# A change to a kernel

A Trainium2 kernel in raw Bass. Each change is traced through the code before it is run; then its result is given, and at the end why.

## The inputs

From the reference program:

~~~python
kernel_name = 'mk_xattn_seq_d4_seqx_r8_0d7540'
~~~

The reference program's inputs, by name, type and shape:

~~~text
x: float32 [8, 128, 128]
ctx_1024: float32 [8, 128, 128]
mask_BxS2_ff1: float32 [8, 128]
L0_xattn_wq: float32 [128, 128]
L0_xattn_wk: float32 [128, 128]
L0_xattn_wv: float32 [128, 128]
L0_xattn_wo: float32 [128, 128]
L0_xattn_bo: float32 [128]
L0_xattn_ln_gamma: float32 [128]
L0_xattn_ln_beta: float32 [128]
L1_xattn_wq: float32 [128, 1024]
L1_xattn_wk: float32 [128, 1024]
L1_xattn_wv: float32 [128, 1024]
L1_xattn_wo: float32 [1024, 128]
L1_xattn_norm_w: float32 [128]
L2_xattn_qkv_w: float32 [384, 128]
L2_xattn_sa_out_w: float32 [128, 128]
L2_xattn_sa_out_b: float32 [128]
L2_xattn_r_w1: float32 [128, 128]
L2_xattn_r_b1: float32 [128]
L2_xattn_r_w2: float32 [1, 128]
L2_xattn_r_b2: float32 [1]
L2_xattn_ca_in_w: float32 [384, 128]
L2_xattn_ca_in_b: float32 [384]
L2_xattn_ca_out_w: float32 [128, 128]
L2_xattn_ca_out_b: float32 [128]
L2_xattn_ff_w1: float32 [512, 128]
L2_xattn_ff_b1: float32 [512]
L2_xattn_ff_w2: float32 [128, 512]
L2_xattn_ff_b2: float32 [128]
L2_xattn_n1_g: float32 [128]
L2_xattn_n1_b: float32 [128]
L2_xattn_n2_g: float32 [128]
L2_xattn_n2_b: float32 [128]
L2_xattn_n3_g: float32 [128]
L2_xattn_n3_b: float32 [128]
L3_xattn_Wq: float32 [16, 128, 8]
L3_xattn_bq: float32 [16, 8]
L3_xattn_Wk: float32 [16, 128, 8]
L3_xattn_bk: float32 [16, 8]
L3_xattn_Wv: float32 [16, 128, 8]
L3_xattn_bv: float32 [16, 8]
L3_xattn_Wo: float32 [128, 128]
L3_xattn_bo: float32 [128]
L3_xattn_gamma: float32 [128]
L3_xattn_beta: float32 [128]
~~~

## The kernel

This version passes the check below. Parts that the changes do not touch are left out, as marked.

~~~python
from contextlib import ExitStack
import numpy as np
import concourse.bass as bass
from concourse import mybir
P = 128
B = 8
T = B * P
HALF = T // 2
H = 16
E = 8
HD = 64
NT = H * HD // P
FF = 512
BLOCK = 64
# ... lines 15 to 19 left out
AX = mybir.AxisListType
# ... lines 21 to 31 left out
WIDTH = {"a1": 2 * H * HD, "v1": H * HD, "o1": H * HD, "f1": FF, "f2": FF}
# ... lines 33 to 41 left out
def build(nc, xt_d, x_d, ctxt_d, mask_d, wmat_d, wcol_d, wrow_d, out_d):
    ctx = ExitStack()
    with ctx:
        def sb(name, shape, dt=F32):
            return ctx.enter_context(nc.sbuf_tensor(name, shape, dt))
        sems = {}
        def sem(name):
            if name not in sems:
                sems[name] = ctx.enter_context(nc.semaphore(name))
            return sems[name]
        wmat = sb("wmat", [P, N_MAT])
        wcol = sb("wcol", [P, len(COLS)])
        wrow = sb("wrow", [P, len(ROWS) * P])
        x = sb("x", [P, B, P])
        resid = sb("resid", [P, B, P])
        xn = sb("xn", [P, B, P])
        xnT = sb("xnT", [P, T])
        ctxT = sb("ctxT", [P, T])
        pad = xn[:, :, :].rearrange("p b t -> p (b t)")
        stackA = sb("stackA", [P, H * T], BF16)
        stackB = sb("stackB", [P, H * T], BF16)
        region = sb("region", [P, 8832])
        parts = sb("parts", [P, 6, T], BF16)
        rest = sb("rest", [P, 4, HALF])
        probs = sb("probs", [P, 2, T])
        vall = sb("vall", [P, B, P])
        vpad = sb("vpad", [P, 2, 4, SLOT])
        opad = sb("opad", [P, SLOT])
        onorm = sb("onorm", [P, 2, P])
        rsum = sb("rsum", [P, 2, P])
        maxs = sb("maxs", [P, 2, H])
        mres = sb("mres", [P, 2, 2, H])
        mparts = sb("mparts", [P, 2, 3, H], BF16)
        mrow = sb("mrow", [3 * H, 2, P], BF16)
        stats6 = sb("stats6", [P, B, 6])
        stats = sb("stats", [P, B, 2])
        rstd = sb("rstd", [P, B])
        half_ = sb("half_", [P, B])
# ... lines 80 to 86 stand in the diff
        zeros = sb("zeros", [P, T], BF16)
        ones = sb("ones", [P, T], BF16)
        rows = sb("rows", [H, 3, T], BF16)
        stackC = region[:, 0:8192].bitcast(BF16)
        psum = ctx.enter_context(nc.psum_tensor("psum", [P, 8, 512], F32))
        def bank(n, k=1):
            return psum[:, n, :] if k == 1 else psum[:, n:n + k, :].rearrange("p a n -> p (a n)")
        def mat(name):
            return wmat[:, MAT_AT[name][0]:MAT_AT[name][1]]
# ... lines 96 to 98 left out
        def row(name, n=1):
            i = ROWS.index(name)
            return wrow[:, i * P:(i + 1) * P].unsqueeze(1).broadcast_to([P, n, P])
        def tok(ap):
            return ap.rearrange("p (b t) -> p b t", t=P)
        class Layer:
# ... lines 105 to 110 left out
            PER = dict(q_mm=2, k_mm=2, v_mm=2, q_p0=2, q_p1=2, q_p2=2, k_p0=2, k_p1=2, k_p2=2, q_rest=2,
                       k_rest=2, q_stacked0=96, q_stacked1=96, k_stacked0=96, k_stacked1=96, smax_mm=2 * B,
                       max_done=2 * B, msplit=4 * B, mparts=B, mT_mm=B, mT_read=B, mrow_in0=8 * B, mrow_in1=8 * B,
                       s_mm=2 * B, exp_done=2 * B, pv_mm=2 * B, vpad_in=B, v_out=2, rsum=B, onorm=B,
                       z_mm=B, z_read=B, q_kept=0, k_kept=0, rows_done=0)
            def sem(self, what):
                return sem(what)
            def past(self, what):
                return ["L0", "L2", "LC", "L3"].index(self.n) * self.PER[what]
        L0 = Layer("L0", "q0", "k0", "v0", "o0", E ** -0.5, stackB, pad, ctxT, padded=True)
        L2 = Layer("L2", "q2", "k2", "v2", "o2", P ** -0.5, stackB, xnT, xnT, self_attn=True)
        LC = Layer("LC", "qc", "kc", "vc", "oc", E ** -0.5, stackC, ctxT, ctxT, "bq_c", "bk_c", "bv_c")
        L3 = Layer("L3", "q3", "k3", "v3", "o3", E ** -0.5, stackB, ctxT, ctxT, "bq_3", "bk_3", "bv_3")
        def heads(e):
            return [(s, 2 * e + s // 4, s % 4) for s in range(8)]
        def pe_kv(e, L):
            for g in range(2):
                mm = e.matmul(bank(2 + g), mat(L.k), L.k_in[:, g * HALF:(g + 1) * HALF], start=True, stop=True)
                mm.then_inc(L.sem("k_mm"), 1)
            for g in range(2):
                for b in range(4):
                    at = (4 * g + b) * P
                    mm = e.matmul(bank(4 + g)[:, b * P:(b + 1) * P], L.v_in[:, at:at + P], mat(L.v),
                                  start=True, stop=True)
                mm.then_inc(L.sem("v_mm"), 1)
# ... lines 136 to 143 left out
        def act_split(e, L, which):
            name = "qk"[which]
            bias = L.bk if which else L.bq
            for g in range(2):
                e.wait_ge(L.sem(f"{name}_mm"), L.past(f"{name}_mm") + g + 1)
                if L.self_attn:
                    e.wait_ge(L.sem(f"{name}_kept"), L.past(f"{name}_kept") + g + 1)
                    src = masked(which, g)
                else:
                    src = bank((2 if which else 6) + g)
                e.activation(parts[:, 3 * which, g * HALF:(g + 1) * HALF], src, ACT.Identity,
                             bias=col(bias) if bias else 0.0).then_inc(L.sem(f"{name}_p0"), 1)
        def masked(which, g):
            return probs[:, which, g * HALF:(g + 1) * HALF]
        def dve_split(e, L, which):
            name = "qk"[which]
            bias = L.bk if which else L.bq
            for g in range(2):
                if L.self_attn:
# ... lines 163 to 168 left out
                    src = masked(which, g)
                else:
                    src = bank((2 if which else 6) + g)
# ... lines 172 to 176 left out
        def pool_split(e, L, which):
            name = "qk"[which]
            for g in range(2):
                e.wait_ge(L.sem(f"{name}_rest"), L.past(f"{name}_rest") + g + 1)
                at = slice(g * HALF, (g + 1) * HALF)
# ... lines 182 to 186 left out
        def sync_stack(e, L, which, g):
# ... lines 188 to 190 left out
            at = slice(g * HALF, (g + 1) * HALF)
# ... lines 192 to 198 left out
        def pe_scores_max(e, L, b):
# ... lines 200 to 204 left out
                e.wait_ge(L.sem("v_out"), L.past("v_out") + 2)
# ... lines 206 to 212 left out
            for half in range(2):
                if b >= 1:
                    e.wait_ge(L.sem("max_done"), L.past("max_done") + 2 * b + half - 1)
                for s, i, j in heads(half):
                    at = (4 * i + j) * T + b * P
                    first = not L.self_attn or s % 4 == 0
                    mm = e.matmul(bank(2 * half, 2)[:, s * P:(s + 1) * P], stackA[:, at:at + P],
                                  L.kstack[:, at:at + P], start=(s % 4 == 0 or not L.self_attn),
                                  stop=not L.self_attn, skip_group_check=True)
                    if L.self_attn and s % 4 == 3:
                        mm = e.matmul(bank(2 * half + s // 4), identB[:, :], causal[:, 0, :],
                                      start=False, stop=True, skip_group_check=True)
                mm.then_inc(L.sem("smax_mm"), 1)
        def pe_max_rows(e, L, b):
            e.wait_ge(L.sem("mparts"), L.past("mparts") + b + 1)
            if b >= 3:
                e.wait_ge(L.sem("z_read"), L.past("z_read") + b - 2)
            t = bank(6 + (b + 1) % 2)[0:3 * H, 384:384 + P // 2].bitcast(BF16)
            e.transpose(t, mparts[:, b % 2, :, :].rearrange("p a h -> p (a h)"), identB[:, :])\
             .then_inc(L.sem("mT_mm"), 1)
        def pe_scores(e, L, b, half):
# ... lines 234 to 236 left out
                e.wait_ge(L.sem("exp_done"), L.past("exp_done") + 2 * b + half)
            for s, i, j in heads(half):
                at = (4 * i + j) * T + b * P
                mm = e.matmul(bank(4, 2)[:, s * P:(s + 1) * P], L.kstack[:, at:at + P],
                              stackA[:, at:at + P], start=(s % 4 == 0 or not L.self_attn),
                              stop=not L.self_attn, skip_group_check=True)
                if L.self_attn and s % 4 == 3:
                    mm = e.matmul(bank(4 + s // 4), identB[:, :], causal[:, 1, :],
                                  start=False, stop=True, skip_group_check=True)
            mm.then_inc(L.sem("s_mm"), 1)
        def pe_out(e, L, b, half):
            e.wait_ge(L.sem("exp_done"), L.past("exp_done") + 2 * b + half + 1)
# ... lines 249 to 252 left out
                    e.wait_ge(L.sem("z_read"), L.past("z_read") + b - 1)
                e.wait_ge(L.sem("mT_read"), L.past("mT_read") + min(b + 2, B))
# ... lines 255 to 259 left out
            for n, (s, i, j) in enumerate(heads(half)):
                pt = probs[:, half, s * P:(s + 1) * P]
                rows_ = slice(32 * j, 32 * j + 32)
                mm = e.matmul(o[rows_, P:2 * P], opad[:, 32 * i:32 * i + 32], pt,
                              start=False, stop=(i == 3), skip_group_check=True)
            mm.then_inc(L.sem("pv_mm"), 1)
# ... lines 266 to 268 left out
                     start=True, stop=True).then_inc(L.sem("z_mm"), 1)
# ... lines 270 to 284 left out
        def act_max_rows(e, L, b):
            e.wait_ge(L.sem("mT_mm"), L.past("mT_mm") + b + 1)
            if b >= 2:
                e.wait_ge(L.sem(f"mrow_in{b % 2}"), L.past(f"mrow_in{b % 2}") + 16 * (b // 2))
            t = bank(6 + (b + 1) % 2)[0:3 * H, 384:384 + P // 2].bitcast(BF16)
            e.copy(mrow[:, b % 2, :], t).then_inc(L.sem("mT_read"), 1)
        def act_exp(e, L, b, half):
            e.wait_ge(L.sem("s_mm"), L.past("s_mm") + 2 * b + half + 1)
            if b >= 1:
                e.wait_ge(L.sem("pv_mm"), L.past("pv_mm") + 2 * b + half - 1)
            e.activation(probs[:, half, :], bank(4, 2), ACT.Exp, scale=L.scale)\
             .then_inc(L.sem("exp_done"), 1)
# ... lines 297 to 303 left out
        def sync_attn(e, L):
            for b in range(B):
                e.wait_ge(L.sem("mT_read"), L.past("mT_read") + b + 1)
                e.dma_start(stack_rows(stackA, ROW_MAX, 3)[:, :, b * P:(b + 1) * P], mrow[:, b % 2, :])\
                 .then_inc(L.sem(f"mrow_in{b % 2}"), 16)
        def pool_v(e, L, b):
            if True:
                e.wait_ge(L.sem("v_out"), L.past("v_out") + b // 4 + 1)
                if b >= 2:
                    e.wait_ge(L.sem("pv_mm"), L.past("pv_mm") + 2 * b - 2)
# ... lines 314 to 316 left out
        def pool_attn(e, L):
            for b in range(B + 2):
                if b < B:
                    pool_split_max(e, L.sem("msplit"), L.past("msplit"), L.sem("max_done"), L.past("max_done"),
                                   L.sem("mT_mm"), L.past("mT_mm"), L.sem("mparts"), b)
                if b >= 2:
                    pool_v(e, L, b - 2)
        def dve_max(e, L, b):
            w = b % 2
            for half in range(2):
                e.wait_ge(L.sem("smax_mm"), L.past("smax_mm") + 2 * b + half + 1)
# ... lines 328 to 334 stand in the diff
            e.wait_ge(L.sem("pv_mm"), L.past("pv_mm") + 2 * b + 2)
            e.reciprocal(rsum[:, b % 2, :], o[:, P:2 * P]).then_inc(L.sem("rsum"), 1)
            e.wait_ge(L.sem("rsum"), L.past("rsum") + b + 1)
            if b >= 2:
                e.wait_ge(L.sem("z_mm"), L.past("z_mm") + b - 1)
            e.tensor_tensor(onorm[:, b % 2, :], o[:, 0:P], rsum[:, b % 2, :], ALU.mult)\
             .then_inc(L.sem("onorm"), 1)
        def dve_z(e, L, b):
            e.wait_ge(L.sem("z_mm"), L.past("z_mm") + b + 1)
            e.wait_ge(sem(f"resid_{L.n}"), 1)
            e.tensor_tensor(x[:, b, :], bank(6 + b % 2)[:, 2 * P:3 * P], resid[:, b, :], ALU.add)\
             .then_inc(L.sem("z_read"), 1)
            dve_stats(e, L.n, b, L.sem("z_read"), L.past("z_read"))
        def dve_stats(e, n, b, ready, past=0):
            e.wait_ge(ready, past + b + 1)
            e.bn_stats(stats6[:, b, :], x[:, b, :]).then_inc(sem(f"bn_{n}"), 1)
            e.wait_ge(sem(f"bn_{n}"), b + 1)
            e.bn_aggr(stats[:, b, :], stats6[:, b, :]).then_inc(sem(f"stats_{n}"), 1)
# ... lines 353 to 359 left out
        def dve_v(e, L):
            for g in range(2):
                e.wait_ge(L.sem("v_mm"), L.past("v_mm") + g + 1)
                out, src = vall[:, 4 * g:4 * g + 4, :], tok(bank(4 + g))
                if L.bv:
                    e.tensor_tensor(out, src, row(L.bv, 4), ALU.add).then_inc(L.sem("v_out"), 1)
                else:
                    e.tensor_copy(out, src).then_inc(L.sem("v_out"), 1)
        def pool_resid(e, n, bias, ready=None):
            if ready:
                e.wait_ge(sem(ready[0]), ready[1])
            e.tensor_tensor(resid[:, :, :], x[:, :, :], row(bias, B), ALU.add).then_inc(sem(f"resid_{n}"), 1)
        def pool_rstd(e, n, src, kind, eps):
            e.wait_ge(sem(f"stats_{src}"), B)
# ... lines 374 to 378 left out
            e.tensor_scalar(rstd[:, :], var, eps, None, ALU.add).then_inc(sem(f"rs_{n}"), 1)
            e.wait_ge(sem(f"rs_{n}"), 1)
            e.tensor_tensor(rstd[:, :], rstd[:, :], small[:, 0:1].broadcast_to([P, B]), ALU.pow)\
             .then_inc(sem(f"rs_{n}"), 1)
        def dve_xn(e, n, src, kind):
            if kind == "plain":
                return
            if kind == "rms":
                e.wait_ge(sem(f"stats_{src}"), B)
                e.tensor_tensor(half_[:, :], stats[:, :, 0], stats[:, :, 0], ALU.mult).then_inc(sem(f"msq_{n}"), 1)
                e.wait_ge(sem(f"msq_{n}"), 1)
                e.tensor_tensor(half_[:, :], half_[:, :], stats[:, :, 1], ALU.add).then_inc(sem(f"msq_{n}"), 1)
            e.wait_ge(sem(f"rs_{n}"), 2)
            for b in range(B):
                if kind == "rms":
                    e.tensor_scalar(xn[:, b, :], x[:, b, :], rstd[:, b:b + 1], None, ALU.mult)\
                     .then_inc(sem(f"xn_{n}"), 1)
                else:
                    e.tensor_scalar(xn[:, b, :], x[:, b, :], stats[:, b, 0:1], rstd[:, b:b + 1],
                                    ALU.subtract, ALU.mult).then_inc(sem(f"xn_{n}"), 1)
        def pe_turn(e, n, kind):
            from_ = x if kind == "plain" else xn
            for g in range(2):
                for b in range(4):
                    if kind != "plain":
                        e.wait_ge(sem(f"xn_{n}"), 4 * g + b + 1)
                    mm = e.transpose(bank(g)[:, b * P:(b + 1) * P], from_[:, 4 * g + b, :], identF[:, :])
                mm.then_inc(sem(f"turn_{n}"), 1)
        def act_turn(e, n, gain=None, bias=None):
            for g in range(2):
                e.wait_ge(sem(f"turn_{n}"), g + 1)
# ... lines 410 to 427 stand in the diff
            for g in range(NT // 4):
                if g >= 1:
                    e.wait_ge(sem("a_out"), g)
                for t in range(4):
# ... lines 432 to 438 stand in the diff
            for g in range(NT // 4):
# ... lines 440 to 727 stand in the diff
            for n in range(8):
                c, g = n // 2, n % 2
                if n >= 4:
                    e.wait_ge(sem("h_out"), n - 3)
                e.matmul(bank(2 + n % 4), mat("f1")[:, c * P:(c + 1) * P], xnT[:, g * HALF:(g + 1) * HALF],
                         start=True, stop=True).then_inc(sem("h_mm"), 1)
            e.wait_ge(sem("h_out"), 8)
            for b in range(B):
                if b >= 2:
                    e.wait_ge(sem("ff_read"), b - 1)
                for c in range(4):
                    mm = e.matmul(bank(b % 2)[:, 0:P], hT[:, c, b * P:(b + 1) * P], mat("f2")[:, c * P:(c + 1) * P],
                                  start=(c == 0), stop=(c == 3))
                mm.then_inc(sem("ff_mm"), 1)
        def act_ff(e):
            for n in range(8):
                c, g = n // 2, n % 2
                e.wait_ge(sem("h_mm"), n + 1)
                e.activation(hT[:, c, g * HALF:(g + 1) * HALF], bank(2 + n % 4), ACT.Relu, bias=col(f"f_b{c}"))\
                 .then_inc(sem("h_out"), 1)
        def dve_ff(e):
            for b in range(B):
                e.wait_ge(sem("ff_mm"), b + 1)
                e.wait_ge(sem("resid_FF"), 1)
                e.tensor_tensor(x[:, b, :], bank(b % 2)[:, 0:P], resid[:, b, :], ALU.add).then_inc(sem("ff_read"), 1)
        L0.extra = [("filled", 16 * 20), ("padrows", 48)]
# ... lines 754 to 756 left out
        def fill(e, stack, r, n, src, done):
            for k in range(0, n, E):
                m = min(E, n - k)
                e.dma_start(stack_rows(stack, r + k, m), src[0:m * H, :]).then_inc(done, 16)
        def put_row(e, stack, r, n, src, done):
            e.dma_start(stack_rows(stack, r, n), src).then_inc(done, 16)
        block = ctx.enter_context(nc.Block())
        @block.sync
        def _(e):
            c0 = MAT_AT["q2"][0]
            e.dma_start(xnT[:, :], xt_d).then_inc(sem("in_xT"), 16)
            e.dma_start(wmat[:, 0:c0], wmat_d[:, 0:c0]).then_inc(sem("in_w0"), 16)
            e.dma_start(ctxT[:, :], ctxt_d).then_inc(sem("in_ctx"), 16)
# ... lines 770 to 774 left out
            e.wait_ge(sem("consts"), 4)
            fill(e, stackA, ROW_ZERO, 16, zeros, sem("filled"))
            fill(e, stackB, ROW_ZERO, 48, zeros, sem("filled"))
            fill(e, stackA, ROW_KEY, 32, ones, sem("filled"))
            fill(e, stackB, ROW_MAX, 32, ones, sem("filled"))
            fill(e, stackA, ROW_MAX, 32, zeros, sem("filled"))
            for g in range(2):
                sync_stack(e, L0, 1, g)
                sync_stack(e, L0, 0, g)
            e.wait_ge(sem("padsplit"), 5)
            e.wait_ge(sem("filled"), 16 * 20)
# ... lines 786 to 793 stand in the diff
            fill(e, stackA, ROW_ZERO, 16, zeros, sem("filledA2"))
            fill(e, stackA, ROW_MAX, 32, zeros, sem("filledA2"))
            fill(e, stackA, ROW_KEY, 32, ones, sem("filledA2b"))
            e.wait_ge(sem("filledB2"), 160)
            e.wait_ge(sem("filledA2"), 96)
            e.wait_ge(sem("filledA2b"), 64)
            e.wait_ge(L2.sem("rows_done"), L2.past("rows_done") + 1)
            put_row(e, stackA, ROW_BLOCK, 1, rows[:, 0, :], sem("blockrows"))
            put_row(e, stackA, ROW_KEY, 1, rows[:, 1, :], sem("blockrows"))
            put_row(e, stackB, ROW_KEY, 1, rows[:, 2, :], sem("blockrows"))
# ... lines 804 to 806 left out
            fill(e, stackC, ROW_ZERO, 48, zeros, sem("filledC"))
            fill(e, stackC, ROW_MAX, 32, ones, sem("filledC"))
            sync_attn(e, L2)
            e.wait_ge(L2.sem("z_read"), L2.past("z_read") + B)
            put_row(e, stackA, ROW_MAX, 4, zeros[0:4 * H, :], sem("clearedQC"))
# ... lines 812 to 816 left out
            e.wait_ge(LC.sem("z_read"), LC.past("z_read") + B)
            put_row(e, stackB, ROW_KEY, 1, zeros[0:H, :], sem("clearedK3"))
# ... lines 819 to 821 left out
            fill(e, stackA, ROW_ZERO, 16 + 32, zeros, sem("clearedQ3"))
            fill(e, stackA, ROW_MAX, 32, zeros, sem("clearedQ3"))
# ... lines 824 to 831 left out
        def _(e):
            c = sem("consts")
            e.memset(zeros[:, :], 0.0).then_inc(c, 1)
            e.memset(ones[:, :], 1.0).then_inc(c, 1)
            p = sem("pre")
            e.memset(identF[:, :], 0.0).then_inc(p, 1)
            e.memset(identB[:, :], 0.0).then_inc(p, 1)
            e.wait_ge(p, 2)
            for m in (identF, identB):
                e.affine_select(out=m[:, :], in_=m[:, :], compare_op=ALU.not_equal, fill=1.0,
                                base=0, pattern=[[-1, P]], channel_multiplier=1).then_inc(c, 1)
            e.memset(vpad[:, :, :, :], 0.0).then_inc(p, 1)
            e.memset(opad[:, :], 0.0).then_inc(p, 1)
            e.memset(small[:, 0:1], -0.5).then_inc(p, 1)
# ... lines 846 to 856 stand in the diff
            e.affine_select(out=cz[:, 1], in_=cz[:, 1], compare_op=ALU.is_ge, fill=CAUSAL,
                            base=0, pattern=[[0, 4], [1, P]], channel_multiplier=-1).then_inc(c, 1)
            pool_split(e, L0, 1)
            pool_split(e, L0, 0)
            e.wait_ge(sem("in_x"), 16)
            e.wait_ge(sem("in_rows"), 16)
            pool_resid(e, "L0", "bo_0")
# ... lines 864 to 871 stand in the diff
            pool_split(e, L2, 0)
            pool_attn(e, L2)
            pool_rstd(e, "TC", "L2", "ln", 1e-5)
            pool_resid(e, "LC", "bo_c")
            pool_split(e, LC, 1)
            pool_split(e, LC, 0)
# ... lines 878 to 885 left out
            pool_rstd(e, "N3", "L3", "ln", 1e-5)
        @block.tensor
        def _(e):
            e.wait_ge(sem("in_w0"), 16)
            e.wait_ge(sem("in_xT"), 16)
            pe_q(e, L0, xnT)
# ... lines 892 to 908 stand in the diff
            e.wait_ge(sem("router"), 2)
            e.matmul(bank(0)[:, 0:2], mat("r1"), small[:, 4:6], start=True, stop=True).then_inc(sem("r_mm"), 1)
            e.wait_ge(sem("r_hidden"), 2)
            e.matmul(bank(1)[:, 0:2], rest[:, 0, 0:P], small[:, 6:8], start=True, stop=True).then_inc(sem("r_mm"), 1)
            pe_q(e, L2, xnT)
            pe_attn(e, L2)
            e.wait_ge(L2.sem("z_read"), L2.past("z_read") + B)
# ... lines 916 to 918 left out
            pe_q(e, LC, xnT)
            pe_attn(e, LC)
            e.wait_ge(LC.sem("z_read"), LC.past("z_read") + B)
# ... lines 922 to 926 left out
            e.wait_ge(sem("xnT_T3"), 2)
            pe_q(e, L3, xnT)
            pe_attn(e, L3)
        @block.scalar
        def _(e):
            e.wait_ge(sem("in_cols"), 16)
# ... lines 933 to 939 stand in the diff
            e.wait_ge(sem("r_mm"), 1)
            e.activation(small[:, 6:8], bank(0)[:, 0:2], ACT.Relu, bias=col("r_b1")).then_inc(sem("r_hidden"), 1)
            act_split(e, L2, 1)
            act_split(e, L2, 0)
            act_attn(e, L2)
            act_split(e, LC, 1)
# ... lines 946 to 955 left out
        def _(e):
            e.wait_ge(sem("in_mask"), 16)
            ps = sem("padsplit")
            u = rest[0:H, 0:2, :].rearrange("p a n -> p (a n)")
            v = rest[0:H, 2:4, :].rearrange("p a n -> p (a n)")
            e.tensor_scalar(u, pad[0:H, :], -1.0, -PAD / L0.scale, ALU.add, ALU.mult).then_inc(ps, 1)
# ... lines 962 to 964 left out
            e.tensor_tensor(v, u, rows[:, 0, :], ALU.subtract).then_inc(ps, 1)
# ... lines 966 to 968 left out
            e.tensor_tensor(rows[:, 2, :], v, rows[:, 1, :], ALU.subtract).then_inc(ps, 1)
            e.wait_ge(ps, 5)
            e.wait_ge(sem("in_ctx"), 16)
            e.tensor_tensor(pad[:, :], ctxT[:, :], pad[:, :], ALU.mult).then_inc(sem("padmul"), 1)
            e.wait_ge(sem("in_cols"), 16)
            dve_split(e, L0, 0)
            dve_split(e, L0, 1)
            dve_v(e, L0)
            dve_attn(e, L0)
            dve_xn(e, "N0", "L0", "ln")
            e.wait_ge(sem("xn_N0"), B)
            e.tensor_tensor(xn[:, :, :], xn[:, :, :], row("g_0", B), ALU.mult).then_inc(sem("aff"), 1)
            e.wait_ge(sem("aff"), 1)
            e.tensor_tensor(x[:, :, :], xn[:, :, :], row("b_0", B), ALU.add).then_inc(sem("aff"), 1)
# ... lines 983 to 1004 left out
            for n in range(3):
                ins = e.tensor_copy(rows[:, n, :].rearrange("p (b c t) -> p b c t", c=2, t=BLOCK),
# ... lines 1007 to 1029 left out
def kernel(**inputs):
# ... lines 1031 to 1036 left out
    l2, ca = a["L2_xattn_qkv_w"], a["L2_xattn_ca_in_w"]
# ... lines 1038 to 1088 left out
~~~

## The check

Each version is built for the chip and then run in the instruction-level simulator with its race detector on. The run must end, and the outputs must be finite and agree with the reference within bounds. A version can fail by a data race, a semaphore race, a deadlock, NaN or inf, wrong values, a read of memory that it has not written, or a refusal by the build. The simulator fills memory that was never written with NaN and refuses most reads of bytes that still belong to an earlier tile.

## Change 1, to the kernel above

~~~diff
--- before.py
+++ after.py
@@ -80,7 +80,6 @@
         small = sb("small", [P, 8])
         keep = sb("keep", [P, 2])
         keepn = sb("keepn", [P, 3, 2])
-        spad = sb("spad", [P, 4, 32])
         identF = sb("identF", [P, P])
         identB = sb("identB", [P, P], BF16)
         causal = sb("causal", [P, 2, HALF], BF16)
@@ -328,7 +327,7 @@
                 if b >= 2 and half == 0:
                     e.wait_ge(L.sem("mparts"), L.past("mparts") + b - 1)
                 e.tensor_reduce(maxs[:, w, 8 * half:8 * half + 8],
-                                bank(2 * half, 2).rearrange("p (h k) -> p h k", k=P), AX.X, ALU.max)\
+                                bank(2 * half, 2).rearrange("p (h k) -> p h k", k=P), AX.X, ALU.max, negate=True)\
                  .then_inc(L.sem("max_done"), 1)
         def dve_norm(e, L, b):
             o = bank(6 + b % 2)
@@ -410,18 +409,12 @@
                 e.activation(xnT[:, g * HALF:(g + 1) * HALF], bank(g), ACT.Identity,
                              scale=col(gain) if gain else 1.0, bias=col(bias) if bias else 0.0)\
                  .then_inc(sem(f"xnT_{n}"), 1)
-        f32A = stackA[:, :].bitcast(F32)
-        f32B = stackB[:, :].bitcast(F32)
-        t32 = f32A.rearrange("p (w h q) -> p w h q", w=2, h=H)
-        tb = stackB[:, :].rearrange("p (w a h q) -> p w a h q", w=2, a=2, h=H)
-        v1 = region[:, 0:4096].rearrange("p (b n) -> p b n", b=4)
-        on1 = region[:, 4096:6144].rearrange("p (w t q) -> p w t q", w=2, q=P)
-        mr1 = region[:, 6144:8192].bitcast(BF16).rearrange("p (w n) -> p w n", w=2)
-        cp1 = region[:, 8192:8704].rearrange("p (w q) -> p w q", w=2)
-        cb = parts[:, 0:2, :]
-        sel1 = rest[:, 0, :].bitcast(BF16).rearrange("p (t n) -> p t n", n=P)
-        rec3 = rest[:, 1, 0:3 * P // 2].bitcast(BF16).rearrange("p (a q) -> p a q", a=3)
-        o1s = rest[:, 2:4, :]
+        u32 = stackA[:, :].bitcast(F32).rearrange("p (w h k) -> p w h k", w=2, h=H)
+        v1 = region[:, 0:B * H * HD].rearrange("p (b n) -> p b n", b=B)
+        pT = rest[:, :, :].rearrange("p (a c) n -> p a (c n)", a=2)
+        pf = parts[:, :, :].rearrange("p a n -> p (a n)").bitcast(F32)
+        on1 = pf[:, 0:2 * NT * P].rearrange("p (t q) -> p t q", t=NT)
+        z1 = pf[:, 2 * NT * P:2 * NT * P + 2 * P]
         a1 = mat("a1").rearrange("p (h n) -> p h n", n=P)
         L1 = lambda what: sem(f"{what}_L1")
         def pe_a1(e):
@@ -432,7 +425,7 @@
                     for h in range(2):
                         r = slice(HD * h, HD * h + HD)
                         at = 2 * (4 * g + t)
-                        mm = e.matmul(bank(h)[:, t * P:(t + 1) * P], a1[r, at, :], a1[r, at + 1, :],
+                        mm = e.matmul(bank(h)[:, t * P:(t + 1) * P], a1[r, at + 1, :], a1[r, at, :],
                                       start=True, stop=True)
                 mm.then_inc(sem("a_mm"), 1)
         def act_a1(e):
@@ -440,288 +433,199 @@
                 e.wait_ge(sem("a_mm"), g + 1)
                 e.copy(a1[:, 8 * g:8 * g + 8, :].rearrange("p (t h) n -> p h t n", h=2),
                        psum[:, 0:2, :].rearrange("p h (t n) -> p h t n", n=P)).then_inc(sem("a_out"), 1)
-        def pe_t1(e, i):
-            for g in range(NT):
-                if g < 2 and i >= 2:
-                    e.wait_ge(L1("on"), 2 * (2 * i - 3) + g + 1)
-                if g == 1 and i >= 1:
-                    e.wait_ge(L1("mT_read"), 2 * i - 1)
-                    if i >= 2:
-                        e.wait_ge(L1("z_read"), 2 * i - 3)
-                if g == 0 and i == 1:
-                    e.wait_ge(L1("v_out"), 4)
-                if i * NT + g >= 2:
-                    e.wait_ge(L1("t_out"), 2 * (i * NT + g - 1))
-                for h in range(2):
-                    mm = e.matmul(bank(2 + g % 2)[:, 2 * h * P:2 * (h + 1) * P], a1[:, 2 * g + h, :],
-                                  xnT[:, 2 * i * P:2 * (i + 1) * P], start=True, stop=True)
-                mm.then_inc(L1("t_mm"), 1)
-        def act_t1(e, i):
-            for g in range(NT):
-                e.wait_ge(L1("t_mm"), i * NT + g + 1)
-                src = bank(2 + g % 2).rearrange("p (h q) -> p h q", h=2)
-                e.copy(t32[:, i % 2, 2 * g:2 * g + 2, :], src).then_inc(L1("t_out"), 1)
-                e.copy(tb[:, i % 2, 0, 2 * g:2 * g + 2, :], src).then_inc(L1("t_out"), 1)
-        def dve_t1(e, i):
-            for g in range(NT):
-                e.wait_ge(L1("t_out"), 2 * (i * NT + g + 1))
-                e.tensor_tensor(tb[:, i % 2, 1, 2 * g:2 * g + 2, :], t32[:, i % 2, 2 * g:2 * g + 2, :],
-                                tb[:, i % 2, 0, 2 * g:2 * g + 2, :], ALU.subtract).then_inc(L1("t_rest"), 1)
-        def pe_v1(e, i):
-            e.wait_ge(L1("staged"), i + 1)
-            for n in range(4):
-                bb, g = n // 2, n % 2
-                if i >= 1:
-                    if n < 2:
-                        e.wait_ge(L1("on"), 2 * (2 * i - 2) + n + 1)
-                        e.wait_ge(L1("t_out"), 2 * NT * (i + 1))
-                    if n == 1:
-                        e.wait_ge(L1("mT_read"), 2 * i)
-                        e.wait_ge(L1("z_read"), 2 * i - 2) if i >= 2 else None
-                elif n < 2:
-                    e.wait_ge(L1("t_out"), 2 * NT)
+        def pe_v1(e):
+            e.wait_ge(sem("a_out"), NT // 4)
+            for n in range(2 * B):
                 if n >= 2:
-                    e.wait_ge(L1("v_out"), 4 * i + n - 1)
-                e.matmul(bank(2 + n % 2), cp1[:, i % 2, bb * P:(bb + 1) * P], mat("v1")[:, g * 512:(g + 1) * 512],
-                         start=True, stop=True).then_inc(L1("v_mm"), 1)
-        def act_v1(e, i):
-            for n in range(4):
-                e.wait_ge(L1("v_mm"), 4 * i + n + 1)
-                e.copy(v1[:, 2 * (i % 2) + n // 2, (n % 2) * 512:(n % 2 + 1) * 512], bank(2 + n % 2))\
-                 .then_inc(L1("v_out"), 1)
-        def pe_max1(e, b, half):
-            i, bb = b // 2, b % 2
-            e.wait_ge(L1("t_rest"), i * NT + 4 * half + 4)
-            if 2 * b + half >= 1:
-                e.wait_ge(L1("max_done"), 2 * b + half)
-            for s in range(8):
-                h = 8 * half + s
-                for n, (ta, ca) in enumerate(((0, 0), (0, 1), (1, 0))):
-                    mm = e.matmul(bank(0, 2)[:, s * P:(s + 1) * P], tb[:, i % 2, ta, h, bb * P:(bb + 1) * P],
-                                  cb[:, ca, b * P:(b + 1) * P], start=(n == 0), stop=(n == 2))
-            mm.then_inc(L1("smax_mm"), 1)
-        def pe_maxrow1(e, b):
-            e.wait_ge(L1("mparts"), b + 1)
-            i = b // 2
-            if b == 0:
-                e.wait_ge(L1("v_out"), 4)
-            elif b % 2:
-                e.wait_ge(L1("t_out"), 2 * NT * min(i + 2, B // 2))
-            else:
-                e.wait_ge(L1("v_out"), 4 * min(i + 1, B // 2))
-            if b >= 2:
-                e.wait_ge(L1("on"), 2 * (b - 1))
-            e.transpose(bank(3)[0:3 * H, 0:P // 2].bitcast(BF16),
-                        mparts[:, b % 2, :, :].rearrange("p a h -> p (a h)"), identB[:, :])\
-             .then_inc(L1("mT_mm"), 1)
+                    e.wait_ge(L1("v_out"), n - 1)
+                e.matmul(bank(n % 2), ctxT[:, n // 2 * P:(n // 2 + 1) * P],
+                         mat("v1")[:, n % 2 * 512:(n % 2 + 1) * 512], start=True, stop=True)\
+                 .then_inc(L1("v_mm"), 1)
+        def act_v1(e):
+            for n in range(2 * B):
+                e.wait_ge(L1("v_mm"), n + 1)
+                e.copy(v1[:, n // 2, n % 2 * 512:(n % 2 + 1) * 512], bank(n % 2)).then_inc(L1("v_out"), 1)
+        def pe_u1(e, i, g):
+            if i * NT + g >= 1:
+                e.wait_ge(L1("u_out"), i * NT + g)
+            for h in range(2):
+                mm = e.matmul(bank(7)[:, 2 * h * P:2 * (h + 1) * P], a1[:, 2 * g + h, :],
+                              ctxT[:, 2 * i * P:2 * (i + 1) * P], start=True, stop=True)
+            mm.then_inc(L1("u_mm"), 1)
+        def act_u1(e, i, g):
+            e.wait_ge(L1("u_mm"), i * NT + g + 1)
+            e.copy(u32[:, i % 2, 2 * g:2 * g + 2, :], bank(7).rearrange("p (h k) -> p h k", h=2))\
+             .then_inc(L1("u_out"), 1)
+        def chunks(b):
+            if b // 2 + 1 >= B // 2:
+                return [(), (), (), ()]
+            return [(3,), (4, 5), (6,), (7,)] if b % 2 else [(0,), (1,), (2,), ()]
         def pe_s1(e, b, half):
             i, bb = b // 2, b % 2
-            if half == 0:
-                e.wait_ge(L1(f"mrow_in{b % 2}"), 16 * (b // 2 + 1))
+            e.wait_ge(L1("u_out"), i * NT + 4 * half + 4)
+            if b >= 1:
+                e.wait_ge(L1("exp_done"), 2 * b + half - 1)
+            for g in range(2):
+                h0 = 8 * half + 4 * g
+                mm = e.matmul(bank(2 * half + g), xnT[:, b * P:(b + 1) * P],
+                              u32[:, i % 2, h0:h0 + 4, bb * P:(bb + 1) * P], start=True, stop=True)
+            mm.then_inc(L1("s_mm"), 1)
+        def pe_turn1(e, b, half):
+            e.wait_ge(L1("norm"), 2 * b + half + 1)
             if 2 * b + half >= 1:
-                e.wait_ge(L1("exp_done"), 2 * b + half)
-            for g in range(2):
-                h0 = 8 * half + 4 * g
-                e.matmul(bank(4 + g), ones[:, 0:P], mr1[:, b % 2, h0 * P:(h0 + 4) * P],
-                         start=True, stop=False)
-                mm = e.matmul(bank(4 + g), cp1[:, i % 2, bb * P:(bb + 1) * P],
-                              t32[:, i % 2, h0:h0 + 4, bb * P:(bb + 1) * P], start=False, stop=True)
-            mm.then_inc(L1("s_mm"), 1)
+                e.wait_ge(L1("pT_out"), 2 * b + half)
+            for s in range(8):
+                mm = e.transpose(bank(4, 2)[:, s * P:(s + 1) * P], probs[:, half, s * P:(s + 1) * P], identF[:, :])
+            mm.then_inc(L1("turn_mm"), 1)
         def pe_out1(e, b, half):
-            e.wait_ge(L1("exp_done"), 2 * b + half + 1)
-            e.wait_ge(L1("v_out"), 4 * (b // 2 + 1))
-            if b >= 1:
-                e.wait_ge(L1("o_out"), 2 * b + half - 1)
+            e.wait_ge(L1("pT_out"), 2 * b + half + 1)
+            if 2 * b + half >= 1:
+                e.wait_ge(L1("o_out"), 2 * b + half)
+            if b >= 2 and b % 2 == 0 and half == 0:
+                e.wait_ge(L1("z_read"), b // 2)
             for s in range(8):
                 t, pp, h = s // 2, s % 2, 8 * half + s
-                mm = e.matmul(bank(6 + half)[HD * pp:HD * pp + HD, t * P:(t + 1) * P],
-                              v1[:, b % 4, h * HD:(h + 1) * HD], probs[:, half, s * P:(s + 1) * P],
+                mm = e.matmul(bank(6)[HD * pp:HD * pp + HD, t * P:(t + 1) * P],
+                              v1[:, b, h * HD:(h + 1) * HD], pT[:, half, s * P:(s + 1) * P],
                               start=True, stop=True)
             mm.then_inc(L1("pv_mm"), 1)
-        def pe_sums1(e, b):
-            if b % 2 == 0 and b // 2 + 1 < B // 2:
-                e.wait_ge(L1("t_out"), 2 * NT * (b // 2 + 2))
-            elif b // 2 + 1 < B // 2:
-                e.wait_ge(L1("v_out"), 4 * (b // 2 + 2))
-            elif b >= 1:
-                e.wait_ge(L1("on"), 2 * b)
-            for i in range(4):
-                for j in range(4):
-                    h = 4 * j + i
-                    mm = e.matmul(bank(2)[32 * j:32 * j + 32, 0:P], spad[:, i, :],
-                                  probs[:, h // 8, (h % 8) * P:(h % 8 + 1) * P],
-                                  start=(i == 0), stop=(i == 3))
-            mm.then_inc(L1("sum_mm"), 1)
-        def pe_spread1(e, b):
-            e.wait_ge(L1("rec3"), 3 * (b + 1))
-            if b >= 1:
-                e.wait_ge(L1("z_read"), b)
-            for half in range(2):
-                for t in range(4):
-                    for n in range(3):
-                        mm = e.matmul(bank(2 + half)[:, t * P:(t + 1) * P], sel1[:, 4 * half + t, :],
-                                      rec3[:, n, :], start=(n == 0), stop=(n == 2))
-                mm.then_inc(L1("spread_mm"), 1)
-        def pe_z1(e, b):
-            e.wait_ge(L1("on"), 2 * b + 2)
-            e.wait_ge(L1("mT_read"), min(b + 3, B))
-            if b == B - 1:
-                pass
+        def pe_z1(e, i):
+            e.wait_ge(L1("o_out"), 4 * (i + 1))
             for t in range(NT):
-                mm = e.matmul(bank(3)[:, 0:P], on1[:, b % 2, t, :], mat("o1")[:, t * P:(t + 1) * P],
+                mm = e.matmul(bank(6)[:, 0:2 * P], mat("o1")[:, t * P:(t + 1) * P], on1[:, t, :],
                               start=(t == 0), stop=(t == NT - 1))
             mm.then_inc(L1("z_mm"), 1)
+        def pe_zturn1(e, i):
+            e.wait_ge(L1("z_out"), i + 1)
+            for bb in range(2):
+                mm = e.transpose(bank(6)[:, (2 + bb) * P:(3 + bb) * P], z1[:, bb * P:(bb + 1) * P], identF[:, :])
+            mm.then_inc(L1("zt_mm"), 1)
         def pe_l1(e):
-            pe_t1(e, 0)
-            pe_v1(e, 0)
-            pe_max1(e, 0, 0)
-            pe_max1(e, 0, 1)
-            pe_maxrow1(e, 0)
+            pe_s1(e, 0, 0)
+            pe_s1(e, 0, 1)
+            for b in range(B):
+                c = chunks(b)
+                if b + 1 < B:
+                    pe_s1(e, b + 1, 0)
+                if b >= 2 and b % 2 == 0:
+                    pe_z1(e, b // 2 - 1)
+                for g in c[0]:
+                    pe_u1(e, b // 2 + 1, g)
+                if b >= 2 and b % 2 == 0:
+                    pe_zturn1(e, b // 2 - 1)
+                pe_turn1(e, b, 0)
+                for g in c[1]:
+                    pe_u1(e, b // 2 + 1, g)
+                pe_out1(e, b, 0)
+                for g in c[2]:
+                    pe_u1(e, b // 2 + 1, g)
+                pe_turn1(e, b, 1)
+                for g in c[3]:
+                    pe_u1(e, b // 2 + 1, g)
+                if b + 1 < B:
+                    pe_s1(e, b + 1, 1)
+                pe_out1(e, b, 1)
+            pe_z1(e, B // 2 - 1)
+            pe_zturn1(e, B // 2 - 1)
+        def act_exp1(e, b, half):
+            e.wait_ge(L1("max_done"), 2 * b + half + 1)
+            if b >= 1:
+                e.wait_ge(L1("turn_mm"), 2 * b + half - 1)
+            for s in range(8):
+                ins = e.activation(probs[:, half, s * P:(s + 1) * P], bank(2 * half, 2)[:, s * P:(s + 1) * P],
+                                   ACT.Exp, bias=maxs[:, b % 2, 8 * half + s:8 * half + s + 1])
+            ins.then_inc(L1("exp_done"), 1)
+        def act_pT1(e, b, half):
+            e.wait_ge(L1("turn_mm"), 2 * b + half + 1)
+            if b >= 1:
+                e.wait_ge(L1("pv_mm"), 2 * b + half - 1)
+            e.copy(pT[:, half, :], bank(4, 2)).then_inc(L1("pT_out"), 1)
+        def act_out1(e, b, half):
+            e.wait_ge(L1("pv_mm"), 2 * b + half + 1)
+            if b >= 2 and b % 2 == 0:
+                e.wait_ge(L1("z_mm"), b // 2)
+            bb = b % 2
+            e.copy(on1[:, 4 * half:4 * half + 4, bb * P:(bb + 1) * P], bank(6).rearrange("p (t q) -> p t q", q=P))\
+             .then_inc(L1("o_out"), 1)
+        def act_z1(e, i):
+            e.wait_ge(L1("z_mm"), i + 1)
+            if i >= 1:
+                e.wait_ge(L1("zt_mm"), i)
+            e.copy(z1, bank(6)[:, 0:2 * P]).then_inc(L1("z_out"), 1)
+        def act_l1(e):
+            act_exp1(e, 0, 0)
+            act_exp1(e, 0, 1)
+            for b in range(B):
+                c = chunks(b)
+                if b >= 2 and b % 2 == 0:
+                    act_z1(e, b // 2 - 1)
+                for g in c[0]:
+                    act_u1(e, b // 2 + 1, g)
+                act_pT1(e, b, 0)
+                for g in c[1]:
+                    act_u1(e, b // 2 + 1, g)
+                if b + 1 < B:
+                    act_exp1(e, b + 1, 0)
+                act_out1(e, b, 0)
+                for g in c[2]:
+                    act_u1(e, b // 2 + 1, g)
+                act_pT1(e, b, 1)
+                for g in c[3]:
+                    act_u1(e, b // 2 + 1, g)
+                act_out1(e, b, 1)
+                if b + 1 < B:
+                    act_exp1(e, b + 1, 1)
+            act_z1(e, B // 2 - 1)
+        def dve_max1(e, b, half):
+            e.wait_ge(L1("s_mm"), 2 * b + half + 1)
+            e.tensor_reduce(maxs[:, b % 2, 8 * half:8 * half + 8],
+                            bank(2 * half, 2).rearrange("p (h k) -> p h k", k=P), AX.X, ALU.max, negate=True)\
+             .then_inc(L1("max_done"), 1)
+        def dve_norm1(e, b, half):
+            n = 2 * b + half + 1
+            p8 = probs[:, half, :].rearrange("p (h k) -> p h k", k=P)
+            sums = mres[:, half, 0, 0:8]
+            rec = mres[:, half, 1, 0:8]
+            e.wait_ge(L1("exp_done"), n)
+            e.tensor_reduce(sums, p8, AX.X, ALU.add).then_inc(L1("sum"), 1)
+            e.wait_ge(L1("sum"), n)
+            e.reciprocal(rec, sums).then_inc(L1("rec"), 1)
+            e.wait_ge(L1("rec"), n)
+            e.tensor_tensor(p8, p8, rec.unsqueeze(2).broadcast_to([P, 8, P]), ALU.mult).then_inc(L1("norm"), 1)
+        def dve_z1(e, i):
+            e.wait_ge(L1("zt_mm"), i + 1)
+            xs = x[:, 2 * i:2 * i + 2, :]
+            e.tensor_tensor(xs, tok(bank(6)[:, 2 * P:4 * P]), xs, ALU.add).then_inc(L1("z_read"), 1)
+            for b in (2 * i, 2 * i + 1):
+                dve_stats(e, "L1", b, L1("z_read"), i - b)
+        def dve_l1(e):
+            dve_max1(e, 0, 0)
+            dve_max1(e, 0, 1)
+            dve_norm1(e, 0, 0)
             for b in range(B):
                 if b + 1 < B:
-                    pe_max1(e, b + 1, 0)
-                pe_s1(e, b, 0)
+                    dve_max1(e, b + 1, 0)
+                dve_norm1(e, b, 1)
+                if b >= 2 and b % 2 == 0:
+                    dve_z1(e, b // 2 - 1)
                 if b + 1 < B:
-                    pe_max1(e, b + 1, 1)
-                if b >= 1:
-                    pe_spread1(e, b - 1)
-                pe_out1(e, b, 0)
-                pe_s1(e, b, 1)
-                if b // 2 + 1 < B // 2:
-                    (pe_v1 if b % 2 else pe_t1)(e, b // 2 + 1)
-                pe_out1(e, b, 1)
-                if b + 1 < B:
-                    pe_maxrow1(e, b + 1)
-                pe_sums1(e, b)
-                if b >= 1:
-                    pe_z1(e, b - 1)
-            pe_spread1(e, B - 1)
-            pe_z1(e, B - 1)
-        def act_maxrow1(e, b):
-            e.wait_ge(L1("mT_mm"), b + 1)
-            if b >= 2:
-                e.wait_ge(L1(f"mrow_in{b % 2}"), 16 * (b // 2))
-            e.copy(mrow[:, b % 2, :], bank(3)[0:3 * H, 0:P // 2].bitcast(BF16)).then_inc(L1("mT_read"), 1)
-        def act_exp1(e, b, half):
-            e.wait_ge(L1("s_mm"), 2 * b + half + 1)
-            if b >= 1:
-                e.wait_ge(L1("sum_mm"), b)
-            e.activation(probs[:, half, :], bank(4, 2), ACT.Exp).then_inc(L1("exp_done"), 1)
-        def act_out1(e, b, half):
-            e.wait_ge(L1("pv_mm"), 2 * b + half + 1)
-            if b >= 1:
-                e.wait_ge(L1("on"), 2 * b + half - 1)
-            e.copy(o1s[:, half, :], bank(6 + half)).then_inc(L1("o_out"), 1)
-        def act_l1(e):
-            for g in range(2):
-                e.copy(cb[:, 0, g * HALF:(g + 1) * HALF], ctxT[:, g * HALF:(g + 1) * HALF]).then_inc(L1("c_part"), 1)
-            act_t1(e, 0)
-            act_v1(e, 0)
-            act_maxrow1(e, 0)
-            for b in range(B):
-                act_exp1(e, b, 0)
-                act_out1(e, b, 0)
-                act_exp1(e, b, 1)
-                if b // 2 + 1 < B // 2:
-                    (act_v1 if b % 2 else act_t1)(e, b // 2 + 1)
-                act_out1(e, b, 1)
-                if b + 1 < B:
-                    act_maxrow1(e, b + 1)
-        def dve_max1(e, b, half):
-            e.wait_ge(L1("smax_mm"), 2 * b + half + 1)
-            if b >= 2 and half == 0:
-                e.wait_ge(L1("mparts"), b - 1)
-            e.tensor_reduce(maxs[:, b % 2, 8 * half:8 * half + 8],
-                            bank(0, 2).rearrange("p (h k) -> p h k", k=P), AX.X, ALU.max)\
-             .then_inc(L1("max_done"), 1)
-        def dve_rec1(e, b):
-            e.wait_ge(L1("sum_mm"), b + 1)
-            r = L1("rec3")
-            e.reciprocal(rsum[:, 0, :], bank(2)[:, 0:P]).then_inc(L1("rec"), 1)
-            e.wait_ge(L1("rec"), 2 * b + 1)
-            if b >= 1:
-                e.wait_ge(L1("spread_mm"), 2 * b)
-            e.tensor_copy(rec3[:, 0, :], rsum[:, 0, :]).then_inc(r, 1)
-            e.wait_ge(r, 3 * b + 1)
-            e.tensor_tensor(rsum[:, 1, :], rsum[:, 0, :], rec3[:, 0, :], ALU.subtract).then_inc(L1("rec"), 1)
-            e.wait_ge(L1("rec"), 2 * b + 2)
-            e.tensor_copy(rec3[:, 1, :], rsum[:, 1, :]).then_inc(r, 1)
-            e.wait_ge(r, 3 * b + 2)
-            e.tensor_tensor(rec3[:, 2, :], rsum[:, 1, :], rec3[:, 1, :], ALU.subtract).then_inc(r, 1)
-        def dve_on1(e, b):
-            for half in range(2):
-                e.wait_ge(L1("spread_mm"), 2 * b + half + 1)
-                e.wait_ge(L1("o_out"), 2 * b + half + 1)
-                if b >= 2:
-                    e.wait_ge(L1("z_mm"), b - 1)
-                e.tensor_tensor(on1[:, b % 2, 4 * half:4 * half + 4, :].rearrange("p t q -> p (t q)"),
-                                bank(2 + half), o1s[:, half, :], ALU.mult).then_inc(L1("on"), 1)
-        def dve_z1(e, b):
-            e.wait_ge(L1("z_mm"), b + 1)
-            e.tensor_tensor(x[:, b, :], bank(3)[:, 0:P], x[:, b, :], ALU.add).then_inc(L1("z_read"), 1)
-            dve_stats(e, "L1", b, L1("z_read"))
-        def dve_l1(e):
-            e.wait_ge(L1("c_part"), 2)
-            e.tensor_tensor(cb[:, 1, :], ctxT[:, :], cb[:, 0, :], ALU.subtract).then_inc(L1("c_rest"), 1)
-            dve_t1(e, 0)
-            dve_max1(e, 0, 0)
-            dve_max1(e, 0, 1)
-            for b in range(B):
-                if b >= 1:
-                    dve_rec1(e, b - 1)
-                if b >= 2:
-                    dve_z1(e, b - 2)
-                if b + 1 < B:
-                    dve_max1(e, b + 1, 0)
+                    dve_norm1(e, b + 1, 0)
                     dve_max1(e, b + 1, 1)
-                if b >= 1:
-                    dve_on1(e, b - 1)
-                if b % 2 == 0 and b // 2 + 1 < B // 2:
-                    dve_t1(e, b // 2 + 1)
-            dve_rec1(e, B - 1)
-            dve_z1(e, B - 2)
-            dve_on1(e, B - 1)
-            dve_z1(e, B - 1)
+            dve_z1(e, B // 2 - 1)
         def pool_split_max(e, chain, chain0, max_done, max0, read, read0, done, b):
             w = b % 2
             e.wait_ge(max_done, max0 + 2 * b + 2)
             if b >= 2:
                 e.wait_ge(read, read0 + b - 1)
-            e.tensor_scalar(mparts[:, w, 0, :], maxs[:, w, :], -1.0, None, ALU.mult).then_inc(chain, 1)
+            e.tensor_copy(mparts[:, w, 0, :], maxs[:, w, :]).then_inc(chain, 1)
             e.wait_ge(chain, chain0 + 4 * b + 1)
-            e.tensor_tensor(mres[:, w, 0, :], maxs[:, w, :], mparts[:, w, 0, :], ALU.add).then_inc(chain, 1)
+            e.tensor_tensor(mres[:, w, 0, :], maxs[:, w, :], mparts[:, w, 0, :], ALU.subtract).then_inc(chain, 1)
             e.wait_ge(chain, chain0 + 4 * b + 2)
-            e.tensor_scalar(mparts[:, w, 1, :], mres[:, w, 0, :], -1.0, None, ALU.mult).then_inc(chain, 1)
+            e.tensor_copy(mparts[:, w, 1, :], mres[:, w, 0, :]).then_inc(chain, 1)
             e.wait_ge(chain, chain0 + 4 * b + 3)
-            e.tensor_tensor(mres[:, w, 1, :], mres[:, w, 0, :], mparts[:, w, 1, :], ALU.add).then_inc(chain, 1)
+            e.tensor_tensor(mres[:, w, 1, :], mres[:, w, 0, :], mparts[:, w, 1, :], ALU.subtract).then_inc(chain, 1)
             e.wait_ge(chain, chain0 + 4 * b + 4)
-            e.tensor_scalar(mparts[:, w, 2, :], mres[:, w, 1, :], -1.0, None, ALU.mult).then_inc(done, 1)
-        def sync_l1(e):
-            for b in range(B):
-                e.wait_ge(L1("mT_read"), b + 1)
-                if b >= 2:
-                    e.wait_ge(L1("s_mm"), 2 * b - 2)
-                e.dma_start(mr1[0:3, b % 2, :].rearrange("d (h t) -> d h t", h=H), mrow[:, b % 2, :])\
-                 .then_inc(L1(f"mrow_in{b % 2}"), 16)
-        def pool_stage1(e, i):
-            if i >= 2:
-                e.wait_ge(L1("s_mm"), 4 * (i - 1))
-            e.tensor_copy(cp1[:, i % 2, :], ctxT[:, 2 * i * P:2 * (i + 1) * P]).then_inc(L1("staged"), 1)
-        def pool_l1(e):
-            e.memset(region[:, 6144:8192], 0.0).then_inc(L1("zero"), 1)
-            e.memset(sel1, 0.0).then_inc(L1("sel"), 1)
-            pool_stage1(e, 0)
-            e.wait_ge(L1("sel"), 1)
-            sv = sel1.rearrange("p (j k) (h d) -> p (j k) h d", k=2, h=2)
-            for j in range(4):
-                e.affine_select(out=sv[:, 2 * j:2 * j + 2], in_=sv[:, 2 * j:2 * j + 2], compare_op=ALU.not_equal,
-                                fill=1.0, base=-32 * j, pattern=[[-2, 2], [-1, 2], [0, HD]],
-                                channel_multiplier=1).then_inc(L1("zero"), 1)
-            pool_stage1(e, 1)
-            for b in range(B):
-                pool_split_max(e, L1("msplit"), 0, L1("max_done"), 0, L1("mT_mm"), 0, L1("mparts"), b)
-                if b % 2 and b // 2 + 2 < B // 2:
-                    pool_stage1(e, b // 2 + 2)
+            e.tensor_copy(mparts[:, w, 2, :], mres[:, w, 1, :]).then_inc(done, 1)
         hT = stackA[:, 0:8192].bitcast(F32).rearrange("p (c t) -> p c t", t=T)
         def pe_ff(e):
             e.wait_ge(sem("xnT_TF"), 2)
@@ -786,8 +690,7 @@
             for n in range(3):
                 put_row(e, stackB, ROW_KEY + n, 1, rows[:, n, :], sem("padrows"))
             sync_attn(e, L0)
-            sync_l1(e)
-            e.wait_ge(L1("smax_mm"), 2 * B)
+            e.wait_ge(L0.sem("z_read"), L0.past("z_read") + B)
             fill(e, stackB, ROW_ZERO, 48, zeros, sem("filledB2"))
             fill(e, stackB, ROW_MAX, 32, ones, sem("filledB2"))
             e.wait_ge(L1("s_mm"), 2 * B)
@@ -846,11 +749,6 @@
             e.memset(causal[:, :, :], 0.0).then_inc(p, 1)
             e.wait_ge(p, 6)
             e.memset(opad[:, :].rearrange("p (i c) -> p i c", c=40)[:, :, 0:E], 1.0).then_inc(c, 1)
-            e.memset(spad[:, :, :], 0.0).then_inc(p, 1)
-            e.wait_ge(p, 7)
-            for i in range(4):
-                e.memset(spad[:, i, i:i + 1], 1.0).then_inc(c, 1)
-            e.memset(spad[:, 0, 4:32], 1.0).then_inc(c, 1)
             cz = causal[:, :, :].rearrange("p a (h k) -> p a h k", k=P)
             e.affine_select(out=cz[:, 0], in_=cz[:, 0], compare_op=ALU.is_ge, fill=CAUSAL,
                             base=0, pattern=[[0, 4], [-1, P]], channel_multiplier=1).then_inc(c, 1)
@@ -864,8 +762,6 @@
             pool_attn(e, L0)
             pool_rstd(e, "N0", "L0", "ln", 1e-5)
             pool_rstd(e, "T1", "X1", "rms", 1e-6)
-            e.wait_ge(sem("stats_L0"), B)
-            pool_l1(e)
             pool_rstd(e, "T2", "L1", "ln", 1e-5)
             pool_resid(e, "L2", "bo_2")
             pool_split(e, L2, 1)
@@ -892,17 +788,19 @@
             e.wait_ge(sem("padmul"), 1)
             e.wait_ge(sem("in_ctx"), 16)
             pe_kv(e, L0)
-            e.wait_ge(sem("consts"), 12)
+            e.wait_ge(sem("consts"), 7)
             e.wait_ge(sem("in_w"), 16)
             pe_a1(e)
-            e.wait_ge(sem("a_out"), NT // 4)
+            pe_v1(e)
+            e.wait_ge(L1("v_out"), 2 * B)
             pe_attn(e, L0)
             e.wait_ge(L0.sem("z_read"), L0.past("z_read") + B)
+            for g in range(NT):
+                pe_u1(e, 0, g)
             pe_turn(e, "T1", "rms")
             e.wait_ge(sem("xnT_T1"), 2)
-            e.wait_ge(L1("zero"), 5)
-            e.wait_ge(L1("c_rest"), 1)
             pe_l1(e)
+            e.wait_ge(L1("z_read"), B // 2)
             pe_turn(e, "T2", "ln")
             e.wait_ge(sem("xnT_T2"), 2)
             pe_kv(e, L2)
@@ -933,7 +831,10 @@
             act_split(e, L0, 0)
             act_split(e, L0, 1)
             act_a1(e)
+            act_v1(e)
             act_attn(e, L0)
+            for g in range(NT):
+                act_u1(e, 0, g)
             act_turn(e, "T1", "norm_w")
             act_l1(e)
             act_turn(e, "T2", "n1_g", "n1_b")
~~~

### Trace

1. Hunks in order.
   - `spad` is dropped from SBUF.
   - `dve_max` gains `negate=True`, so `maxs` holds minus the maximum.
   - The L1 views are replaced: `u32` over `stackA`, `v1` over `region`, `pT` over `rest`, `on1` and `z1` over `parts`.
   - `pe_a1` swaps lhsT and rhs.
   - The L1 routines are rewritten. Banks 0-3 hold scores, 4-5 the turned probabilities, 6 output and z, 7 u. Semaphores are `u_mm`, `u_out`, `s_mm`, `max_done`, `exp_done`, `norm`, `turn_mm`, `pT_out`, `pv_mm`, `o_out`, `z_mm`, `z_out`, `zt_mm`, `z_read`.
   - `pool_split_max` copies and subtracts instead of negating.
   - `sync_l1` goes; the `stackB` refill now waits on `L0.sem("z_read")`.
   - Pool loses the `spad` memsets and `pool_l1`.
   - PE waits `consts` at 7, runs `pe_v1` before L0 attention and eight `pe_u1(e, 0, g)` after it; ACT gets matching calls.

2. Does the sign change agree on both sides? `dve_max` writes -m. The Pool then writes p0 = bf16(-m), r = -m - p0, p1 = bf16(r), and so on. The three parts sum to -m, as the three negated parts did before. This closes.

3. Is `consts` 7 the right count? Memsets of `zeros` and `ones` give 2, the two identity selects 4, the `opad` ones 5, and the two causal selects 7. The `p` waits reach 6: two identities, `vpad`, `opad`, `small`, `causal`. The value 7 is the full total.

4. Do the views fit?
   - `stackA` is 16 x 1024 bf16, which is 8192 fp32, and 2 x 16 x 256 = 8192.
   - `v1` needs 8 x 1024 = 8192 of `region`'s 8832.
   - `parts` is 6144 bf16 = 3072 fp32; `on1` takes 2 x 8 x 128 = 2048 and `z1` 256, ending at 2304.
   - `pT` is 2 x 1024 over the 4 x 512 of `rest`.

   All are inside their tensors, and no new SBUF is allocated.

5. Does the algebra hold after the swap? The product is now K^T Q, so `lhsT = a1` applied to `ctxT` gives u[i,k], and `xnT` block against u gives scores [q,k]. The maximum is taken over the free axis, and `bias=maxs[...]` is a `[P,1]` column holding -m. The ScalarE page of the Trainium skill gives func(scale*in + bias), so this is exp(s - m). Fine.

6. `pe_v1` on banks 0 and 1: it waits `a_out` at 2, which is the number of ACT copies out of these banks. For n >= 2 it waits `v_out` n-1, so n = 2 waits for copy 1 of bank 0, and n = 15 waits for 14 copies, the last of which left bank 1. PE then waits `v_out` 16 before attention. `act_v1` follows `act_a1` on ACT. Closed.

7. `pe_u1` for i = 0: PE has waited for L0's last `z_read`, so bank 7 and `stackA` are free. Each g >= 1 waits `u_out` g, and `act_u1(e, 0, g)` runs eight times on ACT. After this prologue `u_mm` = 8 and `u_out` = 8.

8. Now the main loop on PE, by hand. `chunks(b)` returns `[(0,), (1,), (2,), ()]` for even b and `[(3,), (4, 5), (6,), (7,)]` for odd b, while b//2+1 < 4. Each block pair thus produces g = 0..7: three in the even trip, five in the odd one.
   - Before the loop: `pe_s1(0,0)` waits `u_out` 4 and `pe_s1(0,1)` waits 8. Both are met.
   - Trip b = 0: `pe_s1(1,0)` has i = 0 and waits `u_out` 4 and `exp_done` 1. Then `pe_u1(1,0)`, `pe_turn1(0,0)`, `pe_u1(1,1)`, `pe_out1(0,0)`, `pe_u1(1,2)`, `pe_turn1(0,1)`, `pe_s1(1,1)` with `u_out` 8, `pe_out1(0,1)`. Total u issued: 8 + 3 = 11.
   - Trip b = 1: the first call is `pe_s1(e, b + 1, 0)`, that is `pe_s1(2,0)`.

9. Can that wait be met? `i, bb = b // 2, b % 2` gives i = 1. The line is `e.wait_ge(L1("u_out"), i * NT + 4 * half + 4)`. With NT = 16 x 64 / 128 = 8 and half = 0 this is 12. The only increments of `u_out` are in `act_u1`, one each, and every one waits `u_mm` at i*NT+g+1. The twelfth, `act_u1(e, 1, 3)`, waits `u_mm` 12.

10. Who issues the twelfth `u_mm`? It is `pe_u1(e, 1, 3)`, from `for g in c[0]` with c = chunks(1), c[0] = (3,). In `pe_l1` that loop stands after `if b + 1 < B: pe_s1(e, b + 1, 0)` in the same trip. PE therefore stands at `u_out` >= 12 with 11 possible, and the instruction that would supply the twelfth is behind it on the same queue. The TensorE page of the Trainium skill lets only LDWEIGHTS be pulled ahead and keeps matmuls in program order, so no reordering frees it.

11. Could another engine still raise `u_out`? ACT in trip b = 1 reaches `act_u1(e, 1, 3)` first and blocks on `u_mm` 12, with `u_mm` = 11. DVE has `dve_max1(2,0)` waiting `s_mm` 5, with `s_mm` = 4 after (0,0),(0,1),(1,0),(1,1). Sync waits `L1("s_mm")` at 16. Pool waits on later statistics. No queue holds a further increment. The cycle is PE on `u_out`, ACT on `u_mm`.

12. Can trip b = 0 stop or race sooner?
   - `act_exp1(1,0)` waits `turn_mm` 1 before overwriting `probs` half 0, and `pe_turn1(0,0)` gives it.
   - Bank 6: `pe_out1(0,1)` waits `o_out` 1.
   - Bank 7: g = 1 of i = 1 waits `u_out` 9.
   - `pe_turn1(0,1)` waits `pT_out` 1, freeing banks 4-5.
   - `dve_norm1` chains `sum`, `rec`, `norm` with waits between.
   - `maxs` alternates by b % 2.

   ACT order in trip 0 is u(1,0), pT(0,0), u(1,1), exp(1,0), out(0,0), u(1,2), pT(0,1), out(0,1), exp(1,1), which PE and DVE feed in matching order. Trip 0 completes.

13. The `stackB` refill after `z_read` is ordered behind every L0 score read, and L1 no longer uses `stackB`. Nothing fails there.

14. Weighing: the printed lines show no earlier race or refusal, and the wait of step 9 is unmeetable on every schedule, at the first odd trip. The forecast is that the run stops in L1 with PE waiting for `u_out` 12 and ACT for `u_mm` 12.

Verdict before the run: it deadlocks (chance of passing: 3 in 100).

### Result

The version deadlocked.

~~~text
DeadlockException: Deadlock detected!
simulate(): machine quiescent with 30 timeline(s) still parked — deadlock:
  core 0 I-162: parked on SemWait { wait: SyncWait { sync_type: semaphore, id: 127, ant_name: Some("s_mm_L1"), wait_mode: sem_ge_imm, wait_value: Some(16), wait_reg: None }, receive_overhead_ns: 0 }
  core 0 I-1772: parked on SemWait { wait: SyncWait { sync_type: semaphore, id: 181, ant_name: Some("u_out_L1"), wait_mode: sem_ge_imm, wait_value: Some(12), wait_reg: None }, receive_overhead_ns: 12 }
  core 0 I-4521: parked on SemWait { wait: SyncWait { sync_type: semaphore, id: 180, ant_name: Some("u_mm_L1"), wait_mode: sem_ge_imm, wait_value: Some(12), wait_reg: None }, receive_overhead_ns: 8 }
  core 0 I-5280: parked on SemWait { wait: SyncWait { sync_type: semaphore, id: 127, ant_name: Some("s_mm_L1"), wait_mode: sem_ge_imm, wait_value: Some(5), wait_reg: None }, receive_overhead_ns: 7 }
[cut]
~~~

## Trying a fix

Steps 9 to 11 found it: I-1772 is `pe_s1(2,0)` on `u_out_L1` 12, I-4521 is `act_u1(1,3)` on `u_mm_L1` 12, I-5280 is `dve_max1(2,0)`, and the cut list continues. `chunks` must put g = 3 in the even trip for both queues.

~~~diff
--- before.py
+++ after.py
@@ -460,5 +460,5 @@
             if b // 2 + 1 >= B // 2:
                 return [(), (), (), ()]
-            return [(3,), (4, 5), (6,), (7,)] if b % 2 else [(0,), (1,), (2,), ()]
+            return [(4,), (5,), (6,), (7,)] if b % 2 else [(0,), (1,), (2,), (3,)]
         def pe_s1(e, b, half):
             i, bb = b // 2, b % 2
~~~

Each even trip now issues four u products, so `pe_s1(2,0)` finds `u_out` 12; the odd trip supplies 16 before `pe_s1(2,1)`. PE and ACT share `chunks`, and g = 3 falls between turning half 1 and output half 1 on both. Bank 7 keeps its `u_out` wait, and `u32` slots are rewritten only after their scores. The risk left is a later fault that the deadlock hid, such as a reload of `rest` in left-out lines. Chance of passing: 85 in 100.

The patched version passed the check.

The run confirms that the order of the u groups was the fault and that no second fault fails this check; it was not run on a chip. The patch cures it, adds no wait and gives up only the three-and-five split. "Each even trip" is false: trip 6 issues none. "`chunks` must" is too strong: the odd trip's `c[0]` loop could instead precede `pe_s1`. The risk named in left-out lines did not show.

## Why change 1 failed

The rule comes from the code: a queue may wait only for an increment none of whose suppliers, followed through the other queues too, stands behind that wait. Here ACT supplies `u_out`, but only after a `u_mm` that PE issues behind its own wait. The Trainium skill's TensorE page keeps matmuls in program order. Before the change, `pe_t1` issued all NT groups of the next pair in one even trip, ahead of the odd trip's `pe_max1(e, b + 1, 0)`. A chip would hang as well (not run).

The trace in hindsight. The forecast was right. Steps 8 to 10 decided it, and step 11 named the other queues' waits.

The semaphore list in step 1 is incomplete: the rewritten L1 routines also use `v_mm`, `v_out`, `sum` and `rec`. The forecast does not rest on that list.

The result bears out step 12: trip 0 completes, since the parked PE, ACT and DVE values all belong to the next trip. Step 13, on the refill after `z_read`, was reached if I-162 is the sync queue's wait, since that wait stands behind the `stackB` fills; no race was reported there, and the patched version keeps those lines and passes.

To carry over. When work is spread over loop trips in chunks, count the increments issued on the producing queue before each wait that the same queue reaches, at the first trip that needs the next block; a total that is right per pair of trips can still come one late.
